# A change to a kernel

A Trainium2 kernel in Tile for eight cores. Each change is traced through the code before it is run; then its result is given, and at the end why.

## The inputs

From the reference program:

~~~python
kernel_name = 'mk_vit_tower_cls_d1_tok_img1024_r4_862aa5'
~~~

The reference program's inputs, by name, type and shape, before any split over the cores:

~~~text
x: bfloat16 [64, 3, 224, 224]
cls_tok: bfloat16 [1, 1, 256]
L0_tok_W_embed: bfloat16 [768, 256]
L0_tok_b_embed: bfloat16 [256]
L0_tok_pos_embed: bfloat16 [1, 196, 256]
L0_attn_W_qkv: bfloat16 [768, 256]
L0_attn_b_qkv: bfloat16 [768]
L0_attn_W_proj: bfloat16 [256, 256]
L0_attn_b_proj: bfloat16 [256]
L0_attn_proj_mat: bfloat16 [64, 16]
L0_ffn_gate_w: bfloat16 [256, 32]
L0_ffn_gate_b: bfloat16 [32]
L0_ffn_w1: bfloat16 [32, 256, 1024]
L0_ffn_b1: bfloat16 [32, 1024]
L0_ffn_w2: bfloat16 [32, 1024, 256]
L0_ffn_b2: bfloat16 [32, 256]
~~~

## The kernel

This version passes the check below. Parts that the changes do not touch are left out, as marked.

~~~python
from contextlib import ExitStack
import numpy as np
import ml_dtypes
import concourse.bass as bass
import concourse.tile as tile
from concourse import mybir
from concourse.replica_groups import get_cc_xor_peer_info
BF = mybir.dt.bfloat16
F32 = mybir.dt.float32
F16 = mybir.dt.float16
U32 = mybir.dt.uint32
ALU = mybir.AluOpType
ACT = mybir.ActivationFunctionType
AX = mybir.AxisListType
NT = 13
TOK = 1576
RPC = 128 * NT
CAP = 946
BIG = 100000.0
IMG = 197
ALL8 = ("core_a", "core_b", "hbm")
def input_shard_spec():
    return {
        "x": (ALL8, None, None, None),
        "L0_ffn_w1": (ALL8, None, None),
        "L0_ffn_b1": (ALL8, None),
        "L0_ffn_w2": (ALL8, None, None),
        "L0_ffn_b2": (ALL8, None),
    }
def _pairs():
    res = []
    for i in range(NT):
        n = min(128, TOK - i * 128)
        for b in range(8):
            lo = max(0, b * IMG - i * 128)
            hi = min(n, (b + 1) * IMG - i * 128)
            if hi > lo:
                res.append((i, b, lo, hi))
    return res
def _pack(nc, pool, name, parts, dt, eng):
    arr = np.ascontiguousarray(np.concatenate([p.reshape(128, -1) for p in parts.values()], axis=1))
    d = nc.inline_tensor(arr, name=name + "_c")
    t = pool.tile(list(arr.shape), dt, name=name)
    eng.dma_start(out=t[:], in_=d[:])
    res, o = {}, 0
    for k, p in parts.items():
        w = p.reshape(128, -1).shape[1]
        ap = t[:, o : o + w]
        if p.ndim == 3:
            ap = ap.rearrange("p (a b) -> p a b", b=p.shape[2])
        res[k] = ap
        o += w
    return res
class _Order:
    def __init__(self, banks):
        self.free = {}
        self.busy = {}
        self.banks = {k: [(0.0, b) for b in v] for k, v in banks.items()}
        self.jobs = []
        self.end = 0.0
        self.seq = 0
    def spawn(self, gen, prio, ready=None):
        job = [self.end + 0.2 if ready is None else ready, prio, self.seq, gen, None]
        self.seq += 1
        job[4] = next(gen)
        self.jobs.append(job)
    def alloc(self, kind):
        lst = self.banks[kind]
        k = min(range(len(lst)), key=lambda z: lst[z][0])
        return lst.pop(k)[1]
    def release(self, kind, bank):
        self.banks[kind].append((self.end + 0.15, bank))
    def run(self):
        while self.jobs:
            best = None
            for job in self.jobs:
                eng, cost, kind, cond = job[4]
                if cond is not None and not cond():
                    continue
                start = max(self.free.get(eng, 0.0), job[0])
                if kind is not None:
                    if not self.banks[kind]:
                        continue
                    start = max(start, min(t for t, _ in self.banks[kind]))
                key = (round(start / 0.15), job[1], job[2])
                if best is None or key < best[0]:
                    best = (key, start, job)
            _, start, job = best
            eng, cost = job[4][0], job[4][1]
            self.end = start + cost
            self.free[eng] = self.end
            self.busy[eng] = self.busy.get(eng, 0.0) + cost
            end = self.end
            try:
                job[4] = next(job[3])
                job[0] = end + (0.13 if job[4][0] == eng else 0.2)
            except StopIteration:
                self.jobs.remove(job)
def kernel(tc, ins, outs):
# ... lines 100 to 102 left out
    pairs = _pairs()
    pid_v = nc.vector.partition_id()
    xg = nc.dram_tensor("xg", [8, RPC, 256], BF)
    rret = nc.dram_tensor("rret", [4, 8, 1024, 256], BF)
    addd = nc.dram_tensor("addd", [2, IMG, 256], BF)
    ident_n = np.eye(128, dtype=np.float32)
    em = np.zeros((128, 4, 256), np.float32)
    for r in range(2):
        for kq in range(2):
            for hf in range(2):
                for h4 in range(4):
                    for hl in range(2):
                        em[64 * r + kq * 16 + hf * 8 + h4 * 2 + hl, kq * 2 + hf, h4 * 64 : h4 * 64 + 64] = -1.0
    pm4m = np.zeros((128, 8, 64), np.float32)
    for p in range(128):
        pm4m[p, 4 * (p // 64) + (p // 16) % 4] = 0.5
    vm = np.zeros((128, len(pairs)), np.float32)
    for k, (i, b, lo, hi) in enumerate(pairs):
        vm[lo:hi, k] = 1.0
    tokid_n = np.zeros((128, NT), np.float32)
    tval_n = np.zeros((128, NT), np.float32)
    for i in range(NT):
        for p in range(128):
            tokid_n[p, i] = p * NT + i + 1
            tval_n[p, i] = 1.0 if i * 128 + p < TOK else 0.0
    def row(v):
        return np.tile(np.asarray(v, np.float32), (128, 1))
    with (
        tc.sbuf_pool(name="const", bufs=1) as cp,
        tc.sbuf_pool(name="work", bufs=2) as wp,
        tc.sbuf_pool(name="big", bufs=1) as bigp,
    ):
        es = ExitStack()
        es2 = ExitStack()
        ep = es.enter_context(tc.sbuf_pool(name="early", bufs=1))
        psb = es.enter_context(tc.psum_pool(name="psb", bufs=1))
        banks = [psb.tile([128, 512], F32, name=f"bank{j}") for j in range(8)]
        order = _Order({"m": banks[0:7]})
        kvb = banks[7][:, 0:272].rearrange("p (a b) -> p a b", b=34)
        xs = bigp.tile([97, TOK, 16], BF, name="xs", offset=0)
        we = ep.tile([97, 8, 256], BF, name="we")
        addt = ep.tile([128, NT, 256], BF, name="addt")
        xsi = xs[:, :, :].rearrange("p (b t) x -> p b (t x)", b=8)
        wev = ins["L0_tok_W_embed"].rearrange("(q s m) e -> s q m e", s=2, m=8)
        def load_image(b, parts=(0, 1), engs=None):
            for s in parts:
                for c in range(3):
                    p0 = s * 48 + c * 16
                    src = ins["x"][b, c].rearrange("(h y) w -> y h w", y=16)[:, :, 8 * s : 224]
                    dst = xsi[p0 : p0 + 16, b, 16:].rearrange("p (h w) -> p h w", w=224)[:, :, 0 : 224 - 8 * s]
                    (engs or nc.sync).dma_start(out=dst, in_=src)
        af = addd[:, :, :].rearrange("b t e -> (b t) e")
        def load_add(i):
            n = min(128, TOK - i * 128)
            o = (i * 128) % IMG
            nc.sync.dma_start(out=addt[:n, i, :], in_=af[o : o + n])
# ... lines 159 to 163 left out
        cb = _pack(nc, cp, "cbf", {"ident": ident_n.astype(bf), "esel": em.astype(bf),
                                   "tri": np.triu(np.ones((128, 128)), 1).astype(bf)}, BF, nc.gpsimd)
        nc.scalar.dma_start(out=we[96:97, 0, :], in_=ins["L0_tok_b_embed"].rearrange("(o e) -> o e", o=1))
        load_image(0, (1,), nc.scalar)
        wqn = ep.tile([128, 6, 256], BF, name="wqn")
        nc.gpsimd.dma_start(out=wqn[:], in_=ins["L0_attn_W_qkv"].rearrange("(o p) d -> p o d", p=128))
        nc.scalar.dma_start(out=addt[0:1, 0, :], in_=cls_e)
        nc.scalar.dma_start(out=addt[1:128, 0, :], in_=pos_e[0, 0:127])
        nc.vector.memset(xs[96:97, :, 0], 1.0)
        nc.vector.memset(xsi[:, :, 0:16], 0.0)
        pmn = cp.tile([64, 16], BF, name="pmn")
        nc.gpsimd.dma_start(out=pmn[:], in_=ins["L0_attn_proj_mat"][:, :])
        bn = cp.tile([38, 128], BF, name="bn")
        nc.gpsimd.dma_start(out=bn[0:32], in_=ins["L0_ffn_b1"].rearrange("e (f p) -> (e f) p", p=128))
        nc.gpsimd.dma_start(out=bn[32:38], in_=ins["L0_attn_b_qkv"].rearrange("(o p) -> o p", p=128))
        cf = _pack(nc, cp, "cff", {
            "pm4": pm4m, "half": np.stack([np.arange(128) < 64, np.arange(128) >= 64], axis=1).astype(np.float32),
            "vmask": vm, "iota32": row(np.arange(32)), "tokid": tokid_n, "srcoff": row(np.arange(8) * RPC),
            "below": row([1.0 if c < me else 0.0 for me in range(8) for c in range(8)])}, F32, nc.gpsimd)
        bvb = cp.tile([128, 256], BF, name="bvb")
        nc.gpsimd.dma_start(out=bvb[:], in_=ins["L0_attn_b_qkv"][512:768].rearrange("(o e) -> o e", o=1).broadcast_to([128, 256]))
        nc.gpsimd.dma_start(out=addd[:, 0, :], in_=cls_e.broadcast_to([2, 256]))
        nc.gpsimd.dma_start(out=addd[:, 1:IMG, :], in_=pos_e.broadcast_to([2, 196, 256]))
        bpb = cp.tile([128, 256], BF, name="bpb")
        nc.gpsimd.dma_start(out=bpb[:], in_=ins["L0_attn_b_proj"].rearrange("(o e) -> o e", o=1).broadcast_to([128, 256]))
        wpn = ep.tile([128, 2, 256], BF, name="wpn")
        nc.gpsimd.dma_start(out=wpn[:], in_=ins["L0_attn_W_proj"].rearrange("(o p) d -> p o d", p=128))
        gbb = cp.tile([128, 32], BF, name="gbb")
        nc.gpsimd.dma_start(out=gbb[:], in_=ins["L0_ffn_gate_b"].rearrange("(o e) -> o e", o=1).broadcast_to([128, 32]))
        gw = cp.tile([128, 2, 32], BF, name="gw")
        nc.gpsimd.dma_start(out=gw[:], in_=ins["L0_ffn_gate_w"].rearrange("(k p) e -> p k e", p=128))
        ch = _pack(nc, cp, "cfh", {"iotal": row(np.arange(256)).astype(np.float16), "iotaa": row(np.arange(128)).astype(np.float16)}, F16, nc.gpsimd)
        iotal, iotaa = ch["iotal"], ch["iotaa"]
        ident, esel, tri = cb["ident"], cb["esel"], cb["tri"]
        pm4, half, vmask, iota32 = cf["pm4"], cf["half"], cf["vmask"], cf["iota32"]
        tokid, srcoff, below = cf["tokid"], cf["srcoff"], cf["below"]
        nxt = 1
        for b in range(1, 8):
            load_image(b)
            while nxt < NT and nxt * 128 < (b + 1) * IMG:
                load_add(nxt)
                nxt += 1
        onesm = cp.tile([128, 128], BF, name="onesm")
        nc.vector.memset(onesm[:], 1.0)
        eps4 = cp.tile([128, 1], F32, name="eps4")
        nc.vector.memset(eps4[:], 1e-4)
        eps6 = cp.tile([128, 1], F32, name="eps6")
        nc.vector.memset(eps6[:], 1e-6)
        mhalf = cp.tile([128, 1], F32, name="mhalf")
        nc.vector.memset(mhalf[:], -0.5)
        one1 = cp.tile([128, 1], F32, name="one1")
        nc.vector.memset(one1[:], 1.0)
        warm = cp.tile([128, 1], F32, name="warm")
        nc.scalar.activation(warm[:], eps4[:], ACT.Exp)
        wqT = ep.tile([128, 2, 768], BF, name="wqT")
        wpT = cp.tile([128, 2, 256], BF, name="wpT")
        bT = cp.tile([128, 38], F32, name="bT")
        p4 = cp.tile([128, 2, 256], BF, name="p4")
        pmr = ep.tile([64, 8, 16], BF, name="pmr")
        esel2 = ep.tile([128, 2, 4, 256], BF, name="esel2")
        def weight_prep():
            for k in range(2):
                yield ("PE", 0.5, "m", None)
                bk = order.alloc("m")
                tp = bk[:, :].bitcast(BF)
                for o in range(6):
                    nc.tensor.transpose(tp[:, o * 128 : o * 128 + 128], wqn[:, o, k * 128 : k * 128 + 128], ident)
                yield ("ACT" if k else "DVE", 0.7, None, None)
                if k:
# ... lines 233 to 235 left out
                order.release("m", bk)
            flags["wq"] = True
            yield ("DVE", 0.1, None, None)
            nc.vector.tensor_copy(pmr[:], pmn[:].rearrange("p (o d) -> p o d", o=1).broadcast_to([64, 8, 16]))
            yield ("PE", 0.2, "m", None)
            bk = order.alloc("m")
            tp = bk[:, :].bitcast(BF)
            nc.tensor.transpose(tp[:, 0:64], pmr[:].rearrange("p a b -> p (a b)"), ident[0:64, 0:64])
            nc.tensor.transpose(tp[:, 64:102], bn[:], ident[0:38, 0:38])
            yield ("DVE", 0.1, None, None)
            nc.vector.tensor_copy(bT[:], tp[:, 64:102])
            flags["bT"] = True
            yield ("DVE", 1.4, None, None)
            nc.vector.tensor_tensor(
                p4[:].rearrange("p r (h f) -> p (r h) f", h=4),
                tp[:, 0:64].rearrange("p (o f) -> p o f", o=1).broadcast_to([128, 8, 64]),
                pm4, ALU.mult)
            order.release("m", bk)
            for r in range(2):
                nc.vector.tensor_scalar(esel2[:, r], esel, half[:, r : r + 1], None, ALU.mult)
            flags["p4"] = True
            yield ("PE", 0.3, "m", None)
            bk = order.alloc("m")
            tp = bk[:, :].bitcast(BF)
            for k in range(2):
                for o in range(2):
                    nc.tensor.transpose(tp[:, k * 256 + o * 128 : k * 256 + o * 128 + 128], wpn[:, o, k * 128 : k * 128 + 128], ident)
            yield ("DVE", 0.5, None, None)
            nc.vector.tensor_copy(wpT[:].rearrange("p k d -> p (k d)"), tp[:, 0:512])
            order.release("m", bk)
        h2 = cp.tile([128, NT, 256], F32, name="h2")
        h = h2
        qpT = ep.tile([128, 8, RPC], BF, name="qpT")
        attnT = ep.tile([128, 2, RPC], BF, name="attnT")
        xn2 = cp.tile([128, NT, 256], BF, name="xn2")
        mpk = [ep.tile([128, 128], BF, name=f"mpk{i}") for i in range(6)]
        for t in mpk:
            nc.gpsimd.memset(t[:], 0.0)
        kvs = [ep.tile([128, 8, 34], BF, name=f"kvs{i}") for i in range(2)]
        for t in kvs:
            nc.gpsimd.memset(t[:], 0.0)
        vaug = ep.tile([128, len(pairs), 16, 17], BF, name="vaug")
        nc.gpsimd.tensor_copy(vaug[:, :, :, 16], vmask.rearrange("p (k o) -> p k o", o=1).broadcast_to([128, len(pairs), 16]))
        nc.gpsimd.memset(xn2[:, 12, :], 0.0)
        oh = cp.tile([128, 2, NT, 32], BF, name="oh")
        ohs = cp.tile([128, NT, 32], BF, name="ohs")
        mxv = cp.tile([128, NT, 8], F32, name="mxv")
        mxi = cp.tile([128, NT, 8], U32, name="mxi")
        ei = cp.tile([128, NT, 2], F32, name="ei")
# ... lines 285 to 288 left out
        w1s = bigp.tile([128, 4, 2, 1024], BF, name="w1s", offset=0)
        w2s = bigp.tile([128, 4, 8, 256], BF, name="w2s", offset=16384)
        b2b = bigp.tile([128, 4, 256], BF, name="b2b", offset=32768)
        flags = {}
        state = {"done": 0, "ns": 0, "hold": 0}
        def bf_bank(bank):
            return bank[:, :].bitcast(BF)
        def token_gen(i):
            n = min(128, TOK - i * 128)
            t0 = i * 128
            yield ("PE", 0.97, "m", (lambda: i < 6 or flags.get(("tok", i - 6))))
            hp = order.alloc("m")
            for m in range(8):
                kk = 97 if m == 0 else 96
                nc.tensor.matmul(hp[:n, 0:256], lhsT=xs[:kk, t0 : t0 + n, m], rhs=we[:kk, m, :], start=(m == 0), stop=False)
            nc.tensor.matmul(hp[:n, 0:256], lhsT=ident[:n, :n], rhs=addt[:n, i, :], start=False, stop=True)
            yield ("ACT", 0.27, None, None)
            nc.scalar.copy(h[:n, i, :], hp[:n, 0:256])
            order.release("m", hp)
            st = wp.tile([128, 6], F32, name="bsta", bufs=6)
            mv = wp.tile([128, 2], F32, name="bmva", bufs=6)
            rs = wp.tile([128, 2], F32, name="brsa", bufs=6)
# ... lines 311 to 319 left out
            xn = wp.tile([128, 256], BF, name="xn", bufs=6)
# ... lines 321 to 328 left out
            xT = wp.tile([128, 2, 128], BF, name="xT", bufs=6)
# ... lines 330 to 339 left out
            qkT = wp.tile([128, 4, 128], BF, name="qkT", bufs=6)
# ... lines 341 to 344 left out
            mx = wp.tile([128, 2, 2, 8], F32, name="mx", bufs=6)
            mp = mpk[i % 6]
            F = {}
            cnt_ = {"red": 0}
            def reduce_gen(kq, r):
                f = F[kq, r]
                yield ("DVE", 0.6, None, None)
                nc.vector.tensor_reduce(mx[:n, r, kq, :], f[:n].rearrange("p (h f) -> p h f", f=64), AX.X, ALU.max)
                cnt_["red"] += 1
                if kq == 0:
                    order.release("m", f)
# ... lines 356 to 376 left out
            mT = wp.tile([128, 128], BF, name="mT", bufs=6)
# ... lines 378 to 380 left out
            kp = wp.tile([128, 8, 128], BF, name="kp", bufs=6)
            parts = {"n": 0}
            def kexp_gen(r, f):
                yield ("ACT", 0.57, None, None)
                nc.scalar.activation(kp[:n, r * 4 : r * 4 + 4, :].rearrange("p a b -> p (a b)"), f[:n], ACT.Exp, bias=eps4[:n])
                order.release("m", f)
                parts["n"] += 1
                if parts["n"] == 2:
                    state["hold"] -= 1
            def qexp_gen(r, f):
                yield ("ACT", 0.57, None, None)
                nc.scalar.activation(qpT[:, r * 4 : r * 4 + 4, t0 : t0 + n],
                                     f[:].rearrange("p (a t) -> p a t", t=128)[:, :, :n], ACT.Exp, bias=eps4[:])
                order.release("m", f)
                flags["q", i] = flags.get(("q", i), 0) + 1
# ... lines 396 to 435 left out
        def bias_gen(i, n):
            yield ("POOL", 0.62, None, None)
            nc.gpsimd.tensor_tensor(h[:n, i, :], h[:n, i, :], bpb[:n], ALU.add)
            flags["h", i] = True
# ... lines 440 to 453 left out
        def image_gen(b, sub, i):
# ... lines 455 to 466 left out
            den = wp.tile([128, 16], F32, name="den", bufs=4)
            yield ("DVE", 0.08, None, None)
            nc.vector.tensor_scalar(den[:m], ndv[:, :, 16], 1e-6, None, ALU.add)
            yield ("DVE", 0.17, None, None)
            nc.vector.reciprocal(den[:m], den[:m])
            a_ = wp.tile([128, 16, 16], BF, name="attn", bufs=3)
            yield ("DVE", 0.34, None, None)
            nc.vector.tensor_tensor(a_[:m], ndv[:, :, 0:16],
                                    den[:m].rearrange("p (a o) -> p a o", o=1).broadcast_to([m, 16, 16]), ALU.mult)
            order.release("m", nd)
            yield ("PE", 0.12, "m", None)
            bk = order.alloc("m")
            tp = bf_bank(bk)
            for k in range(2):
                nc.tensor.transpose(tp[:, k * 128 : k * 128 + m], a_[:m, k * 8 : k * 8 + 8, :].rearrange("p a d -> p (a d)"), ident[:m, :m])
            yield ("ACT", 0.26, None, None)
            nc.scalar.copy(attnT[:, :, t0 : t0 + m], tp[:, 0:256].rearrange("p (k t) -> p k t", k=2)[:, :, :m])
            order.release("m", bk)
            flags["im", b] = flags.get(("im", b), 0) + 1
            while state["done"] < NT and all(flags.get(("im", p[1]), 0) == 2 for p in pairs if p[0] == state["done"]):
                order.spawn(proj_gen(state["done"]), state["done"])
                state["done"] += 1
        def proj_gen(i):
            n = min(128, TOK - i * 128)
            t0 = i * 128
            yield ("PE", 0.22, "m", lambda: flags.get(("h", i)))
            pp = order.alloc("m")
            for k in range(2):
                nc.tensor.matmul(pp[:n, 0:256], lhsT=attnT[:, k, t0 : t0 + n], rhs=wpT[:, k, :], start=(k == 0), stop=(k == 1))
            yield ("DVE", 0.33, None, None)
            nc.vector.tensor_tensor(h2[:n, i, :], pp[:n, 0:256], h[:n, i, :], ALU.add)
            order.release("m", pp)
            st = wp.tile([128, 6], F32, name="bstb", bufs=4)
            mv = wp.tile([128, 2], F32, name="bmvb", bufs=4)
            rs = wp.tile([128, 1], F32, name="brsb", bufs=4)
# ... lines 502 to 505 left out
            yield ("POOL", 0.68, None, None)
            nc.gpsimd.tensor_scalar(rs[:n], mv[:n, 1:2], 1e-5, None, ALU.add)
            nc.gpsimd.tensor_tensor(rs[:n], rs[:n], mhalf[:n], ALU.pow)
            xf = wp.tile([128, 256], F32, name="xf", bufs=3)
            if i < 10:
                yield ("POOL", 1.19, None, None)
                nc.gpsimd.tensor_scalar(xf[:n], h2[:n, i, :], mv[:n, 0:1], rs[:n], ALU.subtract, ALU.mult)
            else:
                yield ("DVE", 0.33, None, None)
                nc.vector.tensor_scalar(xf[:n], h2[:n, i, :], mv[:n, 0:1], rs[:n], ALU.subtract, ALU.mult)
            xl = wp.tile([128, 256], BF, name="xl", bufs=3)
            if i < 10:
# ... lines 518 to 526 left out
            if i in sends:
                a, b = sends[i]
                incs.append(cc.remote_dma_broadcast_einops(xgv[:, :, a:b, :], xn2[:, a:b, :], remote_sem=sem[state["ns"]],
                                                           repeat="R p t f -> S R p t f", exact_deps=True))
                state["ns"] += 1
            yield ("PE", 0.24, "m", None)
            bk = order.alloc("m")
            tp = bf_bank(bk)
            for k in range(2):
                nc.tensor.transpose(tp[:, k * 128 : k * 128 + n], xn2[:n, i, k * 128 : k * 128 + 128], ident[:n, :n])
                nc.tensor.transpose(tp[:, 256 + k * 128 : 256 + k * 128 + n], xl[:n, k * 128 : k * 128 + 128], ident[:n, :n])
            xt = wp.tile([128, 4, 128], BF, name="xt2", bufs=3)
            yield ("ACT", 0.48, None, None)
            nc.scalar.copy(xt[:, :, :n], tp[:, 0:512].rearrange("p (k t) -> p k t", k=4)[:, :, :n])
            order.release("m", bk)
            yield ("PE", 0.12, "m", None)
            lp = order.alloc("m")
            for k in range(4):
                nc.tensor.matmul(lp[:n, 0:32], lhsT=xt[:, k, :n], rhs=gw[:, k % 2, :], start=(k == 0), stop=(k == 3))
            lg = wp.tile([128, 32], F32, name="lg", bufs=3)
            yield ("DVE", 0.1, None, None)
            nc.vector.tensor_tensor(lg[:n], lp[:n, 0:32], gbb[:n], ALU.add)
            order.release("m", lp)
            yield ("DVE", 0.2, None, None)
# ... lines 551 to 558 left out
            yield ("POOL", 0.2, None, None) if on_pool else ("DVE", 0.1, None, None)
            eng.tensor_tensor(ohs[:n, i, :], oh[:n, 0, i, :], oh[:n, 1, i, :], ALU.add)
        cntall = cp.tile([128, 8, 32], F32, name="cntall")
        maprx = cp.tile([128, 2, 8, 32], F32, name="maprx")
        with tc.collective(replica_groups=[list(range(8))], shared_outs=[xg[:], cntall[:], maprx[:], rret[:]], sems=14) as cc:
# ... lines 564 to 566 left out
            incs = []
            with tc.manual_schedule(engines={mybir.EngineType.PE, mybir.EngineType.Activation, mybir.EngineType.DVE, mybir.EngineType.Pool}):
                for i in range(NT):
                    order.spawn(token_gen(i), i, 2.2 * i)
                order.spawn(weight_prep(), -1, 2.0)
                order.run()
            nc.sync.dma_start(out=b2b[:], in_=ins["L0_ffn_b2"].rearrange("(o e) d -> o e d", o=1).broadcast_to([128, 4, 256]))
            for e in range(4):
                nc.sync.dma_start(out=w1s[:, e], in_=ins["L0_ffn_w1"][e].rearrange("(k p) f -> p k f", p=128))
                nc.sync.dma_start(out=w2s[:, e], in_=ins["L0_ffn_w2"][e].rearrange("(k p) f -> p k f", p=128))
            print("ORDER", order.free)
            assert state["done"] == NT
            for z, inc in enumerate(incs):
                cc.wait_inc(sem[z], inc, acquire=[xg[:]])
            es.close()
            rp = es2.enter_context(tc.sbuf_pool(name="route", bufs=1))
            es3 = ExitStack()
            psb2 = es2.enter_context(tc.psum_pool(name="psb2", bufs=1))
            mw = es3.enter_context(tc.sbuf_pool(name="moew", bufs=2))
            banks2 = [psb2.tile([128, 512], F32, name=f"bnk{j}") for j in range(8)]
            cps, pps, mps, mps2 = banks2[0], banks2[1], banks2[2], banks2[3]
            for i in range(NT):
                nc.tensor.matmul(cps[:, 0:32], lhsT=onesm[:], rhs=ohs[:, i, :], start=(i == 0), stop=(i == NT - 1))
            cnt = rp.tile([128, 32], F32, name="cnt")
            nc.vector.tensor_copy(cnt[:], cps[:, 0:32])
            inc = cc.remote_dma_broadcast_einops(cntall[:], cnt[:], remote_sem=sem[4], repeat="R p e -> S p R e")
            cc.wait_inc(sem[4], inc, acquire=[cntall[:]])
            ohf = ohs[:].rearrange("p i e -> p (i e)")
            nc.tensor.matmul(pps[:, 0 : NT * 32], lhsT=tri, rhs=ohf, start=True, stop=False, skip_group_check=True)
            for s in range(1, NT):
                nc.tensor.matmul(pps[:, s * 32 : NT * 32], lhsT=onesm[:], rhs=ohf[:, 0 : (NT - s) * 32], start=False, stop=(s == NT - 1), skip_group_check=True)
            tmp = rp.tile([128, 2, NT, 32], F32, name="tmp")
            pkl = rp.tile([128, 2, NT], F32, name="pkl")
            pk = rp.tile([128, 2, NT], F32, name="pk")
            nc.vector.tensor_tensor(tmp[:], pps[:, 0 : NT * 32].rearrange("p (o i e) -> p o i e", o=1, e=32).broadcast_to([128, 2, NT, 32]), oh[:], ALU.mult)
            nc.vector.tensor_reduce(pkl[:], tmp[:], AX.X, ALU.add)
            ei4 = rp.tile([128, 2, NT], F32, name="ei4")
            nc.vector.tensor_scalar(ei4[:], ei[:].rearrange("p i k -> p k i"), 4.0, None, ALU.mult)
            mask = rp.tile([128, 8], F32, name="mask")
            nc.vector.tensor_copy(mask[:], below[:, bass.ds(pid_v * 8, 8)])
            wk = rp.tile([128, NT, 2], F32, name="wk")
            dl = rp.tile([128, NT], F32, name="dl")
            nc.vector.tensor_tensor(dl[:], mxv[:, :, 1], mxv[:, :, 0], ALU.subtract)
            ex = rp.tile([128, NT], F32, name="ex")
            nc.scalar.activation(ex[:], dl[:], ACT.Exp)
            nc.vector.tensor_scalar(dl[:], ex[:], 1.0, None, ALU.add)
            nc.vector.reciprocal(wk[:, :, 0], dl[:])
            nc.vector.tensor_tensor(wk[:, :, 1], ex[:], wk[:, :, 0], ALU.mult)
            bc = rp.tile([128, 32, 8], F32, name="bc")
            base = rp.tile([128, 32], F32, name="base")
            nc.vector.tensor_tensor(bc[:], cntall[:].rearrange("p c e -> p e c"), mask[:].rearrange("p (o c) -> p o c", o=1).broadcast_to([128, 32, 8]), ALU.mult)
            nc.vector.tensor_reduce(base[:], bc[:], AX.X, ALU.add)
            nc.vector.tensor_tensor(tmp[:].rearrange("p k i e -> p (k i) e"), oh[:].rearrange("p k i e -> p (k i) e"),
                                    base[:].rearrange("p (o e) -> p o e", o=1).broadcast_to([128, 2 * NT, 32]), ALU.mult)
            nc.vector.tensor_reduce(pk[:], tmp[:], AX.X, ALU.add)
            nc.vector.tensor_tensor(pk[:], pk[:], pkl[:], ALU.add)
            hi_ = rp.tile([128, 2, NT], F32, name="hi_")
            lo_ = rp.tile([128, 2, NT], F32, name="lo_")
            eh = rp.tile([128, 2, NT], F32, name="eh")
            big_ = rp.tile([128, 2, NT], F32, name="big_")
            nc.vector.tensor_scalar(hi_[:], pk[:], 1.0 / 256.0, -0.498046875, ALU.mult, ALU.add)
            nc.vector.tensor_scalar(hi_[:], hi_[:], 12582912.0, -12582912.0, ALU.add, ALU.add)
            nc.vector.tensor_scalar(big_[:], hi_[:], 3.5, 1024.0, ALU.is_gt, ALU.mult)
            nc.vector.tensor_tensor(eh[:], hi_[:], ei4[:], ALU.add)
            nc.vector.scalar_tensor_tensor(lo_[:], hi_[:], -256.0, pk[:], ALU.mult, ALU.add)
            nc.vector.tensor_tensor(eh[:], eh[:], big_[:], ALU.add)
            nlo = rp.tile([128, 2, NT], F32, name="nlo")
            nc.vector.tensor_scalar(nlo[:], lo_[:], -1.0, None, ALU.mult)
            for z in range(2 * NT):
                k, i = z // NT, z % NT
                A = mw.tile([128, 128], F16, name="A", bufs=10)
                (nc.gpsimd if z % 4 == 3 else nc.vector).tensor_scalar(A[:], iotaa, eh[:, k, i : i + 1], tokid[:, i : i + 1], ALU.is_equal, ALU.mult)
                B = mw.tile([128, 256], F16, name="B", bufs=10)
                if z % 5 in (2, 4):
                    D = mw.tile([128, 256], F16, name="D", bufs=4)
                    nc.scalar.activation(D[:], iotal, ACT.Abs, bias=nlo[:, k, i : i + 1])
                    nc.scalar.activation(B[:], D[:], ACT.Relu, bias=one1[:], scale=-1.0)
                else:
                    nc.vector.tensor_scalar(B[:], iotal, lo_[:, k, i : i + 1], None, ALU.is_equal)
                n = min(128, TOK - i * 128)
                for half_ in range(2):
                    nc.tensor.matmul((mps if half_ == 0 else mps2)[:, 0:128], lhsT=B[:n, half_ * 128 : half_ * 128 + 128],
                                     rhs=A[:n], start=(z == 0), stop=(z == 2 * NT - 1))
            mapl = rp.tile([128, 32, 4, 2], F32, name="mapl")
            nc.vector.tensor_copy(mapl[:, :, :, 0], mps[:, 0:128].rearrange("p (e j) -> p e j", j=4))
            nc.scalar.copy(mapl[:, :, :, 1], mps2[:, 0:128].rearrange("p (e j) -> p e j", j=4))
            inc = cc.remote_dma_broadcast_einops(maprx[:, 0], mapl[:].rearrange("p (s e) j h -> p s (e j h)", s=8), remote_sem=sem[5],
                                                 rearrange="R p S f -> S p R f")
            cc.wait_inc(sem[5], inc, acquire=[maprx[:, 0]])
            jf = rp.tile([128, 2, NT], F32, name="jf")
            rk = rp.tile([128, 2, NT], F32, name="rk")
            ridx = rp.tile([128, 2, NT], U32, name="ridx")
            nc.vector.tensor_scalar(jf[:], ei4[:], 0.0625, -0.375, ALU.mult, ALU.add)
            nc.vector.tensor_scalar(jf[:], jf[:], 12582912.0, -12582912.0, ALU.add, ALU.add)
            nc.vector.scalar_tensor_tensor(rk[:], ei4[:], 2048.0, pk[:], ALU.mult, ALU.add)
            nc.vector.scalar_tensor_tensor(rk[:], jf[:], -31744.0, rk[:], ALU.mult, ALU.add)
            nc.vector.tensor_scalar(big_[:], pk[:], float(CAP) - 0.5, BIG, ALU.is_gt, ALU.mult)
            nc.vector.tensor_tensor(ridx[:], rk[:], big_[:], ALU.add)
            nc.vector.scalar_tensor_tensor(maprx[:, 1], maprx[:, 0], 0.5, srcoff.rearrange("p (c o) -> p c o", o=1).broadcast_to([128, 8, 32]),
                                           ALU.is_gt, ALU.mult)
            gs = rp.tile([128, 32], F32, name="gs")
            nc.vector.tensor_reduce(gs[:], maprx[:].rearrange("p z c f -> p f (z c)"), AX.X, ALU.add)
            gidx = rp.tile([128, 32], U32, name="gidx")
            nc.vector.tensor_scalar(gidx[:], gs[:], 1.0, -1.0, ALU.max, ALU.add)
            xgf = xg[:].rearrange("r t f -> (r t) f")
            order = _Order({"m": banks2})
            span = ((0, 512), (512, CAP))
            ready = {}
            def gather_gen(e, a, xeT):
                xe = mw.tile([128, 256], BF, name="xe", bufs=6)
                yield ("POOL", 0.97, None, lambda: e < 2 or ready.get(("w2", e - 2)))
                nc.gpsimd.indirect_dma_start(
                    out=xe[:], out_offset=None, in_=xgf,
                    in_offset=bass.IndirectOffsetOnAxis(ap=gidx[:, e * 8 + a : e * 8 + a + 1], axis=0))
                order.spawn(xt_gen(e, a, xe, xeT), e, order.end + 2.3)
                if a < 7:
                    order.spawn(gather_gen(e, a + 1, xeT), e, order.end)
                elif e < 3:
                    start(e + 1)
            def xt_gen(e, a, xe, xeT):
                yield ("PE", 0.12, "m", None)
                bk = order.alloc("m")
                tp = bf_bank(bk)
                for k in range(2):
                    nc.tensor.transpose(tp[:, k * 128 : k * 128 + 128], xe[:, k * 128 : k * 128 + 128], ident)
                yield ("DVE", 0.2, None, None)
                nc.vector.tensor_copy(xeT[:, :, a * 128 : a * 128 + 128], tp[:, 0:256].rearrange("p (k t) -> p k t", k=2))
                order.release("m", bk)
                ready["x", e, a // 4] = ready.get(("x", e, a // 4), 0) + 1
            def w1_gen(e, g, xeT, hT):
                c0, c1 = span[g]
                for f in range(8):
                    yield ("PE", 0.43, "m", lambda: ready.get(("x", e, g)) == 4)
                    hp = order.alloc("m")
                    for k in range(2):
                        nc.tensor.matmul(hp[:, 0 : c1 - c0], lhsT=w1s[:, e, k, f * 128 : f * 128 + 128], rhs=xeT[:, k, c0:c1],
                                         start=(k == 0), stop=(k == 1))
                    order.spawn(gelu_gen(e, g, f, hp, hT), e)
            def gelu_gen(e, g, f, hp, hT):
                c0, c1 = span[g]
                yield ("ACT", 0.55, None, None)
                nc.scalar.activation(hT[:, f, c0:c1], hp[:, 0 : c1 - c0], ACT.Gelu, bias=bT[:, e * 8 + f : e * 8 + f + 1])
                order.release("m", hp)
                ready["h", e, g] = ready.get(("h", e, g), 0) + 1
                if ready["h", e, g] == 8:
                    order.spawn(w2_gen(e, g, hT), e)
            def w2_gen(e, g, hT):
                ye = mw.tile([128, 4, 256], BF, name="ye", bufs=3)
                if g == 1:
                    yield ("DVE", 0.1, None, None)
                    nc.vector.memset(ye[:, 3, :], 0.0)
                for a in range(4 * g, 4 * g + 4):
                    n = min(128, CAP - a * 128)
                    yield ("PE", 0.86, "m", None)
                    yp = order.alloc("m")
                    for f in range(8):
                        nc.tensor.matmul(yp[:n, 0:256], lhsT=hT[:, f, a * 128 : a * 128 + n], rhs=w2s[:, e, f, :], start=(f == 0), stop=(f == 7))
                    order.spawn(out_gen(e, a, n, yp, ye), e)
                if g == 1:
                    ready["w2", e] = True
            rinc = {}
            def out_gen(e, a, n, yp, ye):
                g = a // 4
                yield ("DVE", 0.34, None, None)
                nc.vector.tensor_tensor(ye[:n, a % 4, :], yp[:n, 0:256], b2b[:n, e, :], ALU.add)
                order.release("m", yp)
                ready["s", e, g] = ready.get(("s", e, g), 0) + 1
                if ready["s", e, g] == 4:
                    order.spawn(back_gen(e, g, ye), -1)
            def back_gen(e, g, ye):
                yield ("POOL", 0.3, None, None)
                dst = rret[e].rearrange("j (a p) f -> j p a f", p=128)[:, :, 4 * g : 4 * g + 4, :]
                rinc[e, g] = cc.remote_dma_broadcast_einops(dst, ye[:], remote_sem=sem[6 + 2 * e + g],
                                                            repeat="R p a f -> S R p a f", exact_deps=True)
            ys = rp.tile([128, 2, NT, 256], BF, name="ys")
            def zero_gen():
                for k in range(2):
                    yield ("DVE", 1.8, None, None)
                    nc.vector.memset(ys[:, k], 0.0)
            def start(e):
                xeT = mw.tile([128, 2, 1024], BF, name="xeT")
                hT = mw.tile([128, 8, CAP], BF, name="hT")
                order.spawn(gather_gen(e, 0, xeT), e, order.end)
                for g in range(2):
                    order.spawn(w1_gen(e, g, xeT, hT), e + 0.1 * g)
            with tc.manual_schedule(engines={mybir.EngineType.PE, mybir.EngineType.Activation, mybir.EngineType.DVE, mybir.EngineType.Pool}):
                start(0)
                order.spawn(zero_gen(), 9, 20.0)
                order.run()
            print("ORDER2", order.free, order.busy)
            for e in range(4):
                for g in range(2):
                    cc.wait_inc(sem[6 + 2 * e + g], rinc[e, g], acquire=[rret[e, :, 512 * g : 512 * g + 512, :]])
        es3.close()
        lp_ = es2.enter_context(tc.sbuf_pool(name="late", bufs=1, reuse_waits="tile"))
        fin = lp_.tile([128, 8, NT, 256], BF, name="fin")
        o = lp_.tile([128, NT, 256], BF, name="o")
        with tc.collective(replica_groups=[list(range(8))], shared_outs=[fin[:]], sems=4) as cc:
# ... lines 765 to 769 left out
            for i in range(NT):
                n = min(128, TOK - i * 128)
                acc = h2[:n, i, :]
                for k in range(2):
                    nc.gpsimd.indirect_dma_start(
                        out=ys[:n, k, i, :], out_offset=None, in_=rrf,
                        in_offset=bass.IndirectOffsetOnAxis(ap=ridx[:n, k, i : i + 1], axis=0), bounds_check=32 * 1024 - 1, oob_is_err=False)
                    dst = h2[:n, i, :] if k == 0 else o[:n, i, :]
                    nc.vector.scalar_tensor_tensor(dst, ys[:n, k, i, :], wk[:n, i, k : k + 1], acc, ALU.mult, ALU.add)
                if i in pieces:
                    a, b, z = pieces[i]
                    r1 = min(TOK, b * 128)
                    SP = mybir.EngineType.SP
                    for arm in tc.SwitchCoreId([mybir.EngineType.Pool, SP], n=128):
# ... lines 784 to 794 left out
                        cc.wait_inc(sem[z], total, acquire=[fin[:, 1:8, a:b, :]])
                        full = min(b, 12)
                        for c in range(8):
                            src = o[:] if c == 0 else fin[:, c]
                            nc.sync.dma_start(out=of[c * TOK + a * 128 : c * TOK + full * 128].rearrange("(t p) f -> p t f", p=128), in_=src[:, a:full, :])
                            if b == NT:
                                nc.sync.dma_start(out=of[c * TOK + 1536 : c * TOK + TOK], in_=src[0 : TOK - 1536, 12, :])
        es2.close()
~~~

## The check

Each version is built for the chip and then run in the instruction-level simulator with its race detector on. The run must end, and the outputs must be finite and agree with the reference within bounds. A version can fail by a data race, a semaphore race, a deadlock, NaN or inf, wrong values, a read of memory that it has not written, or a refusal by the build. The simulator fills memory that was never written with NaN and refuses most reads of bytes that still belong to an earlier tile. Tile gives a tile its slot at its first write; tiles of one tag take their slots in the order in which the code first writes them, while other ready work may be reordered; a deadlock over slots is found when the kernel is built. The race detector takes semaphore waits and drains, with what follows from them, as order. Queue order serves between TensorE's matmuls and transposes, except in the row-tile case below; on another engine it does not order a compute instruction's write after an earlier compute instruction's read, whatever the distance. It also counts as data races, when nothing orders them, two engines on one PSUM bank and 32-partition quadrant, reads included; two matmuls from different row tiles of one tiling mode into one bank and quadrant; and two Pool instructions in which different Q7 cores both read or both write the same 16 partitions, the cores being counted from each operand's start partition. A wait on an engine's compute instruction covers its earlier compute instructions. Most reads of SBUF or PSUM bytes last written under another tensor's name are refused, padding included.

## Change 1, to the kernel above

~~~diff
--- before.py
+++ after.py
@@ -135,8 +135,10 @@
         es = ExitStack()
         es2 = ExitStack()
         ep = es.enter_context(tc.sbuf_pool(name="early", bufs=1))
-        psb = es.enter_context(tc.psum_pool(name="psb", bufs=1))
+        psb = es2.enter_context(tc.psum_pool(name="psb", bufs=1))
         banks = [psb.tile([128, 512], F32, name=f"bank{j}") for j in range(8)]
+        for t in banks:
+            nc.vector.memset(t[:], 0.0)
         order = _Order({"m": banks[0:7]})
         kvb = banks[7][:, 0:272].rearrange("p (a b) -> p a b", b=34)
         xs = bigp.tile([97, TOK, 16], BF, name="xs", offset=0)
@@ -179,6 +181,7 @@
         cf = _pack(nc, cp, "cff", {
             "pm4": pm4m, "half": np.stack([np.arange(128) < 64, np.arange(128) >= 64], axis=1).astype(np.float32),
             "vmask": vm, "iota32": row(np.arange(32)), "tokid": tokid_n, "srcoff": row(np.arange(8) * RPC),
+            "thr": row(np.tile(np.arange(8) * 128.0 + 0.5, 4)),
             "below": row([1.0 if c < me else 0.0 for me in range(8) for c in range(8)])}, F32, nc.gpsimd)
         bvb = cp.tile([128, 256], BF, name="bvb")
         nc.gpsimd.dma_start(out=bvb[:], in_=ins["L0_attn_b_qkv"][512:768].rearrange("(o e) -> o e", o=1).broadcast_to([128, 256]))
@@ -196,7 +199,7 @@
         iotal, iotaa = ch["iotal"], ch["iotaa"]
         ident, esel, tri = cb["ident"], cb["esel"], cb["tri"]
         pm4, half, vmask, iota32 = cf["pm4"], cf["half"], cf["vmask"], cf["iota32"]
-        tokid, srcoff, below = cf["tokid"], cf["srcoff"], cf["below"]
+        tokid, srcoff, below, thr = cf["tokid"], cf["srcoff"], cf["below"], cf["thr"]
         nxt = 1
         for b in range(1, 8):
             load_image(b)
@@ -581,9 +584,8 @@
             es.close()
             rp = es2.enter_context(tc.sbuf_pool(name="route", bufs=1))
             es3 = ExitStack()
-            psb2 = es2.enter_context(tc.psum_pool(name="psb2", bufs=1))
             mw = es3.enter_context(tc.sbuf_pool(name="moew", bufs=2))
-            banks2 = [psb2.tile([128, 512], F32, name=f"bnk{j}") for j in range(8)]
+            banks2 = banks
             cps, pps, mps, mps2 = banks2[0], banks2[1], banks2[2], banks2[3]
             for i in range(NT):
                 nc.tensor.matmul(cps[:, 0:32], lhsT=onesm[:], rhs=ohs[:, i, :], start=(i == 0), stop=(i == NT - 1))
@@ -653,6 +655,17 @@
             inc = cc.remote_dma_broadcast_einops(maprx[:, 0], mapl[:].rearrange("p (s e) j h -> p s (e j h)", s=8), remote_sem=sem[5],
                                                  rearrange="R p S f -> S p R f")
             cc.wait_inc(sem[5], inc, acquire=[maprx[:, 0]])
+            kept = rp.tile([128, 4], F32, name="kept")
+            wid = rp.tile([128, 4, 10], U32, name="wid")
+            nc.vector.tensor_reduce(kept[:], cntall[:].rearrange("p c (j e) -> p j e c", e=4)[:, bass.ds(pid_v, 1), :, :].rearrange("p o e c -> p (o e) c"), AX.X, ALU.add)
+            nc.vector.tensor_scalar(kept[:], kept[:], float(CAP), None, ALU.min)
+            wf = rp.tile([128, 4, 10], F32, name="wf")
+            nc.vector.tensor_scalar(wf[:, :, 0], kept[:], 512.0, 16.0, ALU.min, ALU.max)
+            nc.vector.tensor_scalar(wf[:, :, 1], kept[:], -512.0, 16.0, ALU.add, ALU.max)
+            nc.vector.tensor_tensor(wf[:, :, 2:10], kept[:].rearrange("p (e o) -> p e o", o=1).broadcast_to([128, 4, 8]),
+                                    thr.rearrange("p (e a) -> p e a", a=8), ALU.is_gt)
+            nc.vector.tensor_scalar(wf[:, :, 2:10], wf[:, :, 2:10], 240.0, 16.0, ALU.mult, ALU.add)
+            nc.vector.tensor_copy(wid[:], wf[:])
             jf = rp.tile([128, 2, NT], F32, name="jf")
             rk = rp.tile([128, 2, NT], F32, name="rk")
             ridx = rp.tile([128, 2, NT], U32, name="ridx")
@@ -696,11 +709,12 @@
             def w1_gen(e, g, xeT, hT):
                 c0, c1 = span[g]
                 for f in range(8):
-                    yield ("PE", 0.43, "m", lambda: ready.get(("x", e, g)) == 4)
+                    yield ("PE", 0.43, "m", lambda: ready.get(("x", e, g)) == 4 and ready.get(("r", e, 0)) and ready.get(("r", e, 1)))
                     hp = order.alloc("m")
+                    sr = nc.tensor.shape_register(e % 2 * 10 + g)
                     for k in range(2):
-                        nc.tensor.matmul(hp[:, 0 : c1 - c0], lhsT=w1s[:, e, k, f * 128 : f * 128 + 128], rhs=xeT[:, k, c0:c1],
-                                         start=(k == 0), stop=(k == 1))
+                        nc.tensor.matmul(hp[:, 0 : c1 - c0].shape_from_register(sr), lhsT=w1s[:, e, k, f * 128 : f * 128 + 128],
+                                         rhs=xeT[:, k, c0:c1].shape_from_register(sr), start=(k == 0), stop=(k == 1))
                     order.spawn(gelu_gen(e, g, f, hp, hT), e)
             def gelu_gen(e, g, f, hp, hT):
                 c0, c1 = span[g]
@@ -712,18 +726,22 @@
                     order.spawn(w2_gen(e, g, hT), e)
             def w2_gen(e, g, hT):
                 ye = mw.tile([128, 4, 256], BF, name="ye", bufs=3)
-                if g == 1:
-                    yield ("DVE", 0.1, None, None)
-                    nc.vector.memset(ye[:, 3, :], 0.0)
                 for a in range(4 * g, 4 * g + 4):
-                    n = min(128, CAP - a * 128)
-                    yield ("PE", 0.86, "m", None)
+                    yield ("PE", 0.86, "m", lambda: ready.get(("r", e, 2 + a)))
                     yp = order.alloc("m")
+                    sr = nc.tensor.shape_register(e % 2 * 10 + 2 + a)
                     for f in range(8):
-                        nc.tensor.matmul(yp[:n, 0:256], lhsT=hT[:, f, a * 128 : a * 128 + n], rhs=w2s[:, e, f, :], start=(f == 0), stop=(f == 7))
-                    order.spawn(out_gen(e, a, n, yp, ye), e)
+                        nc.tensor.matmul(yp[:, 0:256].shape_from_register(sr), lhsT=hT[:, f, a * 128 : a * 128 + 128],
+                                         rhs=w2s[:, e, f, :].shape_from_register(sr), start=(f == 0), stop=(f == 7))
+                    order.spawn(out_gen(e, a, 128, yp, ye), e)
                 if g == 1:
                     ready["w2", e] = True
+            def width_gen(e):
+                for j in range(10):
+                    yield ("PE", 0.3, None, lambda: e < 2 or ready.get(("w2", e - 2)))
+                    v = nc.tensor.value_load(wid[0:1, e, j : j + 1], min_val=16, max_val=512)
+                    nc.tensor.move_shape([nc.tensor.shape_register(e % 2 * 10 + j)], [[(1, v), (1, 1), (1, 1), (1, 1)]])
+                    ready["r", e, j] = True
             rinc = {}
             def out_gen(e, a, n, yp, ye):
                 g = a // 4
@@ -743,9 +761,13 @@
                 for k in range(2):
                     yield ("DVE", 1.8, None, None)
                     nc.vector.memset(ys[:, k], 0.0)
+            hTs = [mw.tile([128, 8, 1024], BF, name=f"hT{z}", bufs=1) for z in range(2)]
+            for t in hTs:
+                nc.gpsimd.memset(t[:, :, CAP:1024], 0.0)
             def start(e):
                 xeT = mw.tile([128, 2, 1024], BF, name="xeT")
-                hT = mw.tile([128, 8, CAP], BF, name="hT")
+                hT = hTs[e % 2]
+                order.spawn(width_gen(e), e, order.end)
                 order.spawn(gather_gen(e, 0, xeT), e, order.end)
                 for g in range(2):
                     order.spawn(w1_gen(e, g, xeT, hT), e + 0.1 * g)
~~~

### Trace

1. Hunks in order.
 - `psb` moves from `es` to `es2`; eight DVE memsets zero the eight PSUM banks.
 - `"thr"` joins the `cff` pack: 32 fp32 per partition, 128 bytes in `cp`.
 - `thr` is unpacked.
 - `psb2` is removed and `banks2 = banks`, including `banks[7]`, which held `kvb`.
 - `kept`, `wid`, `wf` are new in `rp`, computed on DVE from `cntall`.
 - `w1_gen` gains conditions `("r", e, 0)` and `("r", e, 1)`, and shape register `e % 2 * 10 + g`.
 - `w2_gen` loses the memset of `ye[:, 3]`, takes 128 rows always, and uses register `e % 2 * 10 + 2 + a`.
 - `width_gen` is new: ten loads and ten shape moves per expert, on PE.
 - `hT` changes from a two-slot tag of 946 columns to two tiles of 1024, with Pool zeroing columns 946 to 1023.

2. PSUM space and lifetime. `psb` has 8 tiles of `[128, 512]` F32, 2 KiB each, so all eight banks. With `psb2` gone, nothing else in the printed code asks for PSUM. `es.close()` now frees only `ep`; `psb` lives until `es2.close()`. Is it harmful that `ep`, entered before `psb`, closes first? `ep` is SBUF and `psb` is PSUM, and on the SBUF side `ep` is still the last opened when closed. `rp` and `mw` open after it. Whether the builder wants one stack across both memories is not shown; a small doubt remains.

3. Bank memsets. They are DVE writes of 4-byte elements to PSUM, which the Trainium skill's PSUM page allows. Each first PE use of a bank follows in program order on the same tile, so Tile puts a wait between them. The same page says such writes do not touch the written-bits; every printed accumulation begins with `start=` true on its first matmul, and `pps` begins with `start=True` for its whole width. The zeros do not enter a sum.

4. Width arithmetic. `cntall` is `[128, 8, 32]`; `"p c (j e) -> p j e c", e=4` gives strides 4, 1, 32 for j, e, c. The slice `bass.ds(pid_v, 1)` selects four experts, and `(o e)` merges a size-1 dim, giving `[128, 4, 8]`. `pid_v` is a Vector value and the reduce is on Vector. Is expert `4*j + l` held by core j? `mapl` splits `(s e)` with `s=8`, and `jf` is floor(e/4); `rk` becomes 1024j + 8192l + pk. That agrees with `rret[l, j]`. The read follows `cc.wait_inc(sem[4], inc, acquire=[cntall[:]])`. The identity of `pid_v` with the slot number is what `below[:, bass.ds(pid_v * 8, 8)]` already encodes.

5. Numbers. For kept = 946: slot 0 is 512, slot 1 is 434, equal to `span[1]` width 946 - 512. For kept = 300: 512 is not reached, so 300; slot 1 is max(-212, 16) = 16. For kept = 0: 16 and 16. Slots 2 to 9 compare with 128a + 0.5: kept 897 makes a = 7 give 240 + 16 = 256, kept 896 gives 16, and row 896 is then not needed. All lie in `min_val=16, max_val=512`, all are integers, and the U32 copy is exact. `wf` is wholly written (columns 0, 1, 2 to 9) before `wid` copies it. `thr` comes from the pack DMA, under the pack's tile name.

6. Are needed rows computed? `big_` drops pk above 945.5, so kept rows are 0 to kept-1. w1 covers min(kept, 512) columns of group 0 and kept-512 of group 1. w2 writes 256 columns whenever row 128a is kept. Both the output and moving operands take the same register, with base offsets left in place (`xeT[:, k, c0:c1]`, `w2s[:, e, f, :]`). `[(1, v), (1, 1), (1, 1), (1, 1)]` leaves one step-1 run of v elements.

7. The unwritten parts. Gelu reads `hp[:, 0 : c1 - c0]` at full width, and `out_gen` reads `yp[:n, 0:256]`. Could columns past v be NaN or another tile's? The bank tile was zeroed whole, and later writers in both phases use the same `bank` names, so the name test holds; this is where the removal of `psb2` matters. The skill's PSUM page says `first_mm` clears bits, not data, and bytes not written stay readable. Old contents are fp32 sums or pairs of bf16 from transposes; an fp32 word whose upper bf16 is finite has a non-full exponent, so it is finite too. Stale values pass through Gelu into token columns of `hT` past kept; as `lhsT` columns they affect only output rows past kept, which `ridx` never names. No reference value is touched.

8. `hT`. For a = 7, `hT[:, f, 896:1024]` is read: columns 896 to 945 come from Gelu's 512:946 and 946 to 1023 from `nc.gpsimd.memset(t[:, :, CAP:1024], 0.0)`, traced before `start(0)`. Expert 2 reuses `hTs[0]`; its Gelu writes never touch 946 and up. The write after expert 0's w2 reads is tracked by Tile across PE and ACT.

9. `ye`. With n = 128, rows 0 to 127 of all four blocks are written for both groups, so removing the memset leaves nothing unwritten before `back_gen` sends `ye[:]`.

10. Shape register reuse. Registers 0 to 9 serve experts 0 and 2, 10 to 19 serve 1 and 3. `width_gen(2)` waits for `ready["w2", 0]`, set at the end of g = 1. Could g = 0's w2 of expert 0 still be pending, then see expert 2's widths? Gathers go a = 0 to 7 in a chain, so group 0's w1 is ready four gathers of 0.97 earlier and has the lower priority number; its eight Gelus finish first, and its `w2_gen` is spawned first with a lower seq at equal prio. It needs four PE steps and g = 1 needs four later ones, so g = 0 ends first. The trace order is fixed by `manual_schedule`, and the moves follow the old matmuls on PE. How a queued matmul captures a shape register is not stated by the Trainium skill.

11. Can `order.run` stall? `width_gen(0)` and `(1)` have no condition that fails, and kind `None` needs no bank. `w1_gen` then gets r 0 and r 1, and `w2_gen` gets r 2+a; the lambda reads `a` while suspended at that trip. For e = 2 both gather and width wait only on `("w2", 0)`, which depends on nothing of expert 2. No cycle; each bank taken has a release in `xt_gen`, `gelu_gen` or `out_gen`.

12. PE loads. `value_load(wid[0:1, e, j : j + 1])` reads SBUF written once by DVE; Tile inserts the DVE-to-PE wait, and `wid` is never rewritten. 40 loads, each value used by the next line only.

13. Space. New `mw` is 2560 + 5120 + 2048 + 3072 + 8192 + 6144 + 32768 = 59904 bytes, 2496 more than before. `late` holds 53248 + 6656 = 59904 above the same `rp`, so that peak already existed. Net growth is `kept`, `wid`, `wf` and `thr`, under 600 bytes. The printed tags come to about 205000 of about 212,800 bytes.

14. Weighing. No printed line yields a fault. The riskiest access is the full-width read of partly written banks, closed by `nc.vector.memset(t[:], 0.0)` with `banks2 = banks`. Residual doubts are the pool closing order and the shape-register rules. The forecast is a pass.

Verdict before the run: it passes the check (chance of passing: 72 in 100).

### Result

The version passed the check.

## Why change 1 passed

A near version read memory that it had not written, or went out of bounds:

~~~text
concourse.bass_interp.WorkerFailure: Worker process crashed during simulation: 1 (exit code 1), 2 (exit code 1), 3 (exit code 1), 4 (exit code 1), 5 (exit code 1), 6 (exit code 1), 7 (exit code 1), 8 (exit code 1)
Worker 1 raised RuntimeError: Attempt to read data for psum tensor bnk1_2303 (id: 10) accessed memory that's potentially conflicting with
- bank1_112 (line 139, id: 2)
(The other workers' errors are in this exception's `raised`, and on stderr.)
~~~

From that version to this one:

~~~diff
--- before.py
+++ after.py
@@ -136,6 +136,8 @@
         es2 = ExitStack()
         ep = es.enter_context(tc.sbuf_pool(name="early", bufs=1))
-        psb = es.enter_context(tc.psum_pool(name="psb", bufs=1))
+        psb = es2.enter_context(tc.psum_pool(name="psb", bufs=1))
         banks = [psb.tile([128, 512], F32, name=f"bank{j}") for j in range(8)]
+        for t in banks:
+            nc.vector.memset(t[:], 0.0)
         order = _Order({"m": banks[0:7]})
         kvb = banks[7][:, 0:272].rearrange("p (a b) -> p a b", b=34)
@@ -583,7 +585,6 @@
             rp = es2.enter_context(tc.sbuf_pool(name="route", bufs=1))
             es3 = ExitStack()
-            psb2 = es2.enter_context(tc.psum_pool(name="psb2", bufs=1))
             mw = es3.enter_context(tc.sbuf_pool(name="moew", bufs=2))
-            banks2 = [psb2.tile([128, 512], F32, name=f"bnk{j}") for j in range(8)]
+            banks2 = banks
             cps, pps, mps, mps2 = banks2[0], banks2[1], banks2[2], banks2[3]
             for i in range(NT):
~~~

The place where this could most easily break is the full-width read of a bank that a narrowed matmul only partly wrote. With `shape_from_register(sr)` the matmul writes as few as 16 columns, while `gelu_gen` still reads `hp[:, 0 : c1 - c0]` and `out_gen` reads `yp[:n, 0:256]`. The columns beyond the register's width must hold bytes written earlier under the same tensor name.

Two edits secure that: `nc.vector.memset(t[:], 0.0)` over all eight banks, and `banks2 = banks`, so both phases use the `bank` tiles.

The near version kept `psb2` with its own `bnk` tiles. Its message names a read of `bnk1_2303` that met bytes of `bank1_112`: the second phase read columns last written under the first phase's tensor. The message does not name the instruction, but the code narrows it. `bnk1` is `pps`, whose first matmul writes columns 0 to 415 under the new name; that covers the 256 columns of `out_gen`, so the reader is the full-width Gelu read, past column 415. The deciding rule, that most reads of bytes last written under another tensor's name are refused, comes from the check and this message.

What is left in those columns is harmless by the code: it reaches only token rows at or past `kept`, which `ridx` never names. That bytes which a matmul does not write keep their old data on a chip is stated by the skill's PSUM page.

The trace in hindsight. Step 7 decided it, naming the partial write, the zeroed banks and the shared name. Step 3's "every printed accumulation begins with `start=` true on its first matmul" holds for the printed lines.

Step 5's "For kept = 300: 512 is not reached, so 300; slot 1 is max(-212, 16) = 16" recounts correctly. Step 13's sums recount: 59904 bytes for `mw`, 59904 for `late`, growth 2496; its figure of about 205000 counts the printed tiles.

Step 10's order of the two `w2_gen` jobs rests on a reading of `_Order`, not a run of it. The pass settles for the builder the pool closing order of step 2 and for the simulator the shape-register doubt of step 10; the chip side is not run.

To carry over. When a matmul's width becomes a run-time register while its readers keep the full width, check that every column read was written earlier under the same PSUM tensor's name, and that stale columns reach only rows nothing uses.
